# A change to a kernel

A Trainium2 kernel in raw Bass for eight cores. Each change is traced through the code before it is run; then its result is given, and at the end why.

## The inputs

From the reference program:

~~~python
kernel_name = 'mk_prb_d1_jaxref_1024_64761f'
def setup_inputs(seed: int = 0):
    np.random.seed(seed)
    _w = jnp.asarray
    def _L0_attn_setup():
        import jax, jax.numpy as jnp
        import numpy as np
        key = jax.random.key(seed)
        ks = jax.random.split(key, 5)
        B, T, D = (4, 4096, 1024)
        x = jax.random.normal(ks[0], (B, T, D), dtype=jnp.float32)
        Wqkv = jax.random.normal(ks[1], (D, 3 * D), dtype=jnp.float32) * D ** (-0.5)
        bqkv = jax.random.normal(ks[2], (3 * D,), dtype=jnp.float32) * 0.02
        Wout = jax.random.normal(ks[3], (D, D), dtype=jnp.float32) * D ** (-0.5)
        bout = jax.random.normal(ks[4], (D,), dtype=jnp.float32) * 0.02
        return {'x': x, 'Wqkv': Wqkv, 'bqkv': bqkv, 'Wout': Wout, 'bout': bout}
    _L0_attn_in = _L0_attn_setup()
    def _L0_ffn_setup():
        import jax, jax.numpy as jnp
        import numpy as np
        D_IN, D_HID = (1024, 4096)
        def _ternary(key, shape):
            return jax.random.randint(key, shape, -1, 2).astype(jnp.float32)
        def _tlin(x, w, s):
            return jnp.einsum('bsi,oi->bso', x, w) * s
        key = jax.random.key(seed)
        ks = jax.random.split(key, 12)
        inv = lambda fan: 1.0 / np.sqrt(fan).astype(np.float32)
        return {'x': jax.random.normal(ks[0], (4, 2048, D_IN), dtype=jnp.float32), 'w1_w': _ternary(ks[1], (D_HID, D_IN)), 'w1_s': jax.random.uniform(ks[2], (D_HID,), dtype=jnp.float32) * inv(D_IN), 'w2_w': _ternary(ks[3], (D_HID, D_IN)), 'w2_s': jax.random.uniform(ks[4], (D_HID,), dtype=jnp.float32) * inv(D_IN), 'h1_w': _ternary(ks[5], (D_HID, D_HID)), 'h1_s': jax.random.uniform(ks[6], (D_HID,), dtype=jnp.float32) * inv(D_HID), 'h2_w': _ternary(ks[7], (D_HID, D_HID)), 'h2_s': jax.random.uniform(ks[8], (D_HID,), dtype=jnp.float32) * inv(D_HID), 'w3_w': _ternary(ks[9], (D_IN, D_HID)), 'w3_s': jax.random.uniform(ks[10], (D_IN,), dtype=jnp.float32) * inv(D_HID)}
    _L0_ffn_in = _L0_ffn_setup()
    _d = {
        "L0_attn_x": _L0_attn_in["x"],
        "L0_attn_Wqkv": _L0_attn_in["Wqkv"],
        "L0_attn_bqkv": _L0_attn_in["bqkv"],
        "L0_attn_Wout": _L0_attn_in["Wout"],
        "L0_attn_bout": _L0_attn_in["bout"],
        "L0_ffn_w1_w": _L0_ffn_in["w1_w"],
        "L0_ffn_w1_s": _L0_ffn_in["w1_s"],
        "L0_ffn_w2_w": _L0_ffn_in["w2_w"],
        "L0_ffn_w2_s": _L0_ffn_in["w2_s"],
        "L0_ffn_h1_w": _L0_ffn_in["h1_w"],
        "L0_ffn_h1_s": _L0_ffn_in["h1_s"],
        "L0_ffn_h2_w": _L0_ffn_in["h2_w"],
        "L0_ffn_h2_s": _L0_ffn_in["h2_s"],
        "L0_ffn_w3_w": _L0_ffn_in["w3_w"],
        "L0_ffn_w3_s": _L0_ffn_in["w3_s"],
    }
    _x0 = _d["L0_attn_x"]
    _d["L0_attn_x"] = jax.random.normal(jax.random.fold_in(jax.random.key(seed), 1), (4, 4096, 1024), dtype=_x0.dtype)
    del _x0
    return _d
~~~

## The kernel

This version passes the check below. Parts that the changes do not touch are left out, as marked.

~~~python
import numpy as np
import ml_dtypes
import concourse.bass as bass
import concourse.mybir as mybir
from concourse.bass_utils import run_bass_kernel_spmd
from contextlib import ExitStack
F32 = mybir.dt.float32
BF16 = mybir.dt.bfloat16
F16 = mybir.dt.float16
AF = mybir.ActivationFunctionType
ALU = mybir.AluOpType
B, T, D, H = 4, 4096, 1024, 4096
NCORES = 8
TT = 1024
DC = D // 128
HC = H // 128
# ... lines 17 to 22 stand in the diff
OPERAND = [
    {1: 0, 2: 2, 3: 5, 4: 6, 5: 1, 6: 3, 7: 4},
    {1: 7, 2: 9, 3: 10, 4: 3, 5: 8, 6: 0, 7: 1},
# ... lines 26 to 29 left out
NR = 9
class Ring:
# ... lines 32 to 34 left out
    def add(self, key):
        self.at[key] = len(self.items)
        self.items.append(key)
def ring_order():
    ring = Ring()
    for i in range(4):
        for kind in ("k", "q", "v"):
# ... lines 42 to 44 left out
    for t in range(2):
        for u in range(16):
            ring.add(("w1", t, u))
            ring.add(("w2", t, u))
            if t == 0 and u >= WO_FROM:
                ring.add(("wo",) + divmod(u - WO_FROM, 4))
        for g in range(NG):
            for part in ("S1", "A11", "A21", "A22", "A12"):
                ring.add((part, t, g))
# ... lines 54 to 88 stand in the diff
    x_hbm = nc.dram_tensor("x_fm", [D, T], F32, kind="ExternalInput").ap()
    wqkv = nc.dram_tensor("wqkv_t", [12, 128, 2048], F32, kind="ExternalInput").ap()
    wout = nc.dram_tensor("wout_t", [4, 128, 2048], F32, kind="ExternalInput").ap()
    w1 = nc.dram_tensor("w1_t", [16, 128, 2048], F32, kind="ExternalInput").ap()
    w2 = nc.dram_tensor("w2_t", [16, 128, 2048], F32, kind="ExternalInput").ap()
# ... lines 94 to 96 left out
    consts = nc.dram_tensor("consts", [128, 168], F32, kind="ExternalInput").ap()
    ones_h = nc.dram_tensor("ones_bf", [128, 128], BF16, kind="ExternalInput").ap()
# ... lines 99 to 101 left out
    RING = ring_order()
    PLACE, BEFORE = psum_order()
    with ExitStack() as ctx:
        en = ctx.enter_context
        cst = en(nc.sbuf_tensor("cst", [128, 168], F32))
        ones_sb = en(nc.sbuf_tensor("ones_sb", [128, 128], BF16))
        kv_acc = en(nc.sbuf_tensor("kv_acc", [128, 8], F32))
        kvp = en(nc.sbuf_tensor("kvp", [128, 8], F32))
        blk = en(nc.sbuf_tensor("blk", [128, 11 * 8192], F16))
        ring = en(nc.sbuf_tensor("ring", [128, NR * 2048], F16))
        ta = en(nc.sbuf_tensor("ta", [128, 512], F32))
        tb = en(nc.sbuf_tensor("tb", [128, 512], F32))
        tu = en(nc.sbuf_tensor("tu", [128, 512], F32))
        ps = en(nc.psum_tensor("ps", [128, 4096], F32))
        BK, BV, BO, S1C, S2C, H1C, H2C, S3C = 8, 16, 24, 32, 64, 96, 128, 160
        def block(b, lo=0, n=8192):
            return blk[:, b * 8192 + lo:b * 8192 + lo + n]
        def chunk(b, c, n=1):
            return block(b, c * 512, n * 512)
        def f32_at(b, lo, n):
            return block(b, lo // 2, 2 * n).bitcast(F32)
# ... lines 123 to 128 stand in the diff
        rstd_b = f32_at(5, 8192, TT)
        rq_b = f32_at(5, 12288, TT)
        rstdn_b = f32_at(6, 0, TT)
        prod = f32_at(6, 4096, TT)
        qbuf = [block(7), block(8)]
        xn_buf = [block(9), block(10)]
        xo = [f32_at(10, j * 4096, TT) for j in range(4)]
        sil = [ta[:, :].bitcast(F16), tb[:, :].bitcast(F16)]
        pt = [f32_at(1, j * 2048, 512) for j in range(8)]
        ot = [f32_at(3, j * 2048, 512) for j in range(8)]
        quads = blk[:, :].rearrange("p (b c t) -> p b c t", b=11, c=16)
        def rows(buf, c, n=TT):
# ... lines 141 to 156 stand in the diff
        s_save = sem("s_save")
# ... lines 158 to 186 stand in the diff
            t, g = divmod(G, NG)
            layer = 0 if g < 16 else 1 if g < 32 else 2
            return t, layer, g - LAYER_BASE[layer]
# ... lines 190 to 196 left out
            return t * 12 + layer * 4 + q + 1
        def taken(key):
            kind, i, n = key
# ... lines 200 to 210 stand in the diff
                return s_var, i + 1
            if kind == "w1":
                return s_sil, i * HC + n + 1
            if kind == "w2":
                return s_A, i * HC + n + 1
            return s_add, n + 1
# ... lines 217 to 223 stand in the diff
                return s_mm[kind], i * HC + 2 * n + 2
            if kind == "wo":
                return s_wo, i * DC + 2 * n + 2
# ... lines 227 to 230 left out
        count = [0] * NR
        for pos, (kind, _, _) in enumerate(RING.items):
# ... lines 233 to 235 left out
        def landed(eng, key):
            pos = RING.at[key]
            eng.wait_ge(s_w[pos % NR], fills[pos])
            return slot(pos)
        def weight_source(kind, i, n):
            if kind in ("k", "q", "v"):
                return wqkv[{"q": 0, "k": 4, "v": 8}[kind] + n, :, :]
            if kind in ("w1", "w2", "wo"):
                return {"w1": w1, "w2": w2, "wo": wout}[kind][n, :, :]
            quarter = ("A11", "A21", "A22", "A12").index(kind)
            layer, j = where(n)[1:]
            return (h1, h2, w3)[layer][j * 4 + quarter, :, :]
        def pool_program(po):
# ... lines 249 to 254 stand in the diff
                        po.wait_ge(s_S[2], ring_done(pos - NR)[1])
                po.dma_start(out=slot(pos), in_=weight_source(kind, i, n)).then_inc(s_w[pos % NR], 16)
        def out_rows(j, q):
            return j + (4 if q in (21, 22) else 0)
        Y = [(t, j, q) for t in range(2) for j in range(4) for q in (11, 22, 21, 12)]
        Y_AT = {key: n for n, key in enumerate(Y)}
        def y_place(t, j, q):
# ... lines 262 to 279 stand in the diff
                    sp.wait_ge(s_po[n % 4], 16 * (n // 4))
                sp.dma_start(out=xo[n % 4], in_=x_hbm[c * 128:(c + 1) * 128, t * TT:(t + 1) * TT]
                             ).then_inc(s_xo[n % 4], 16)
            for n in range(3):
                load_x(n)
            for n in range(2 * DC):
                t, c = divmod(n, DC)
                sp.wait_ge(s_add, n + 1)
# ... lines 288 to 291 left out
            for j in range(4):
                sp.wait_ge(s_po[j], 64)
            def load_part(n):
                t, j, q = Y[n]
                r, col = y_place(t, j, q)
                sp.dma_start(out=pt[n % 8], in_=part_h[r, col]).then_inc(s_pt[n % 8], 16)
            for t in range(2):
                sp.wait_ge(s_P[7], group_of(t, 1, 15) + 1)
                if t == 0:
                    sp.wait_ge(s_P[2], group_of(0, 1, 15) + 1)
                    sp.dma_start(out=xn_buf[0], in_=xn1_h).then_inc(s_load, 16)
                for n in range(16 * t, 16 * t + 8):
                    load_part(n)
                for n in range(16 * t, 16 * t + 16):
                    _, j, q = Y[n]
                    r, col = y_place(t, j, q)
                    sp.wait_ge(s_y[q], t * 4 + j + 1)
                    sp.dma_start(out=out_h[r, col], in_=ot[n % 8]).then_inc(s_ot[n % 8], 16)
                    if n + 8 < 16 * t + 16:
                        load_part(n + 8)
            for j in range(8):
# ... lines 313 to 323 stand in the diff
                    pe.wait_ge(s_y[11], y_count(last))
# ... lines 325 to 373 stand in the diff
                    pe.wait_ge(s_load, 16)
                for u in range(16):
                    a = landed(pe, ("w1", t, u))
                    b = landed(pe, ("w2", t, u))
# ... lines 378 to 388 stand in the diff
                    if t == 0 and u >= WO_FROM:
                        attention_out(*divmod(u - WO_FROM, 4))
            def attention_out(s, u):
# ... lines 392 to 404 stand in the diff
            def product(k, G, w, first):
                t, layer, j = where(G)
                for kc in range(16):
                    if j == 0 and k in (1, 2, 3):
                        quad = {1: 11, 2: 21, 3: 22}[k]
                        if layer > 0:
                            pe.wait_ge(s_g[quad], t * 32 + LAYER_BASE[layer - 1] + kc + 1)
                        else:
                            pe.wait_ge(s_A, t * HC + 2 * kc + (1 if k == 1 else 2))
                    if j == 0 and k >= 4 and kc % 4 == 0:
                        pe.wait_ge(s_T[{4: 4, 5: 1, 6: 2, 7: 3}[k]], t_count(t, layer, kc // 4))
# ... lines 416 to 419 left out
            def finish(G):
                t, _, g = G // NG, 0, G % NG
# ... lines 422 to 426 left out
            def group(G):
# ... lines 428 to 450 left out
                product(2, G, landed(pe, ("A12", t, g)), False)
                pe.wait_ge(s_b, G + 1)
                pe.wait_ge(s_S[3], G + 1)
# ... lines 454 to 502 stand in the diff
                if t == 1:
                    ac.wait_ge(s_y[21], 4)
                    ac.wait_ge(s_y[12], 4)
                for n in range(HC):
                    v = t * HC + n
# ... lines 508 to 514 stand in the diff
                if layer == 2:
                    return
                n = j if q in (11, 12) else j + 16
                col = (H1C, H2C)[layer] + n
                ac.wait_ge(*after)
                if G == 0 and q == 22:
                    for r in range(4):
                        ac.wait_ge(s_po[r], 64)
                ac.activation(chunk(RESULT[layer][q], j), src, AF.Gelu,
                              scale=cst[:, col:col + 1]).then_inc(s_g[q], 1)
# ... lines 525 to 527 left out
            def group(G):
# ... lines 529 to 532 left out
                ac.wait_ge(s_P[1], G + 1)
                if g > 0:
                    if where(G - 1)[1] < 2:
                        ac.wait_ge(s_g[21], result_count(G - 1))
                    else:
                        ac.wait_ge(s_y[21], y_count(G - 1))
                else:
                    ac.wait_ge(s_A, (t + 1) * HC)
                ac.activation(ta[:, :], bank(1, G), AF.Identity).then_inc(s_a, 1)
# ... lines 542 to 598 stand in the diff
                ve.wait_ge(s_tp, j + 1)
                ve.scalar_tensor_tensor(prod, prod, 1.0, rstdn_b, ALU.mult, ALU.mult,
                                        accum_out=kvp[:, oc:oc + 1]).then_inc(s_tm, 1)
                ve.wait_ge(s_tm, j + 1)
                ve.tensor_add(kv_acc[:, oc:oc + 1], kv_acc[:, oc:oc + 1], kvp[:, oc:oc + 1]).then_inc(s_kv, 1)
            def scale_by_norm(s):
                ve.wait_ge(s_rq, s + 1)
                for oc in range(DC):
                    ve.tensor_mul(rows(qbuf[s], oc), rows(qbuf[s], oc), rq_b).then_inc(s_qs, 1)
            def scale_by_kv():
                ve.wait_ge(s_kv, 4 * DC)
                ve.wait_ge(s_qs, 2 * DC)
                for s in range(2):
                    for oc in range(DC):
                        ve.tensor_scalar(rows(qbuf[s], oc), rows(qbuf[s], oc), kv_acc[:, oc:oc + 1], None,
                                         ALU.mult).then_inc(s_qk, 1)
            def t_sum(n, t, layer, q):
                o = OPERAND[layer]
                count = t_count(t, layer, q)
                if n == 1:
                    out, a, b = o[5], o[5], o[1]
                elif n == 2:
                    ve.wait_ge(s_T[1], count)
                    out, a, b = o[6], o[3], o[5]
                elif n == 3:
                    ve.wait_ge(s_T[2], count)
                    out, a, b = o[7], o[6], o[1]
                else:
                    ve.wait_ge(s_T[2], count)
                    out, a, b = o[4], o[2], o[6]
                ve.tensor_tensor(chunk(out, 4 * q, 4), chunk(a, 4 * q, 4), chunk(b, 4 * q, 4),
                                 ALU.subtract).then_inc(s_T[n], 1)
            def gate(t):
# ... lines 632 to 644 stand in the diff
                    if t == 0 and upper and j < 8:
                        key_value(3, j)
# ... lines 647 to 658 left out
            def attention_out(first):
                for n in range(first, first + 2):
# ... lines 661 to 667 stand in the diff
                if layer < 2:
                    return
                n = Y_AT[(t, j, q)]
                col = S3C + out_rows(j, q)
                ve.wait_ge(*after)
# ... lines 673 to 675 left out
                ve.scalar_tensor_tensor(ot[n % 8], sum_ap, cst[:, col:col + 1], pt[n % 8],
                                        ALU.mult, ALU.add).then_inc(s_y[q], 1)
            def rest_22(G):
# ... lines 679 to 685 left out
                ve.tensor_tensor(tu[:, :], bank(7, G), ta[:, :], ALU.add).then_inc(s_u3, 1)
                ve.wait_ge(s_u3, G + 1)
                ve.tensor_tensor(tu[:, :], bank(5, G), tu[:, :], ALU.add).then_inc(s_c22, 1)
                output(G, 22, tu[:, :], (s_c22, G + 1))
            def rest_21_12(G):
                ve.wait_ge(s_P[4], G + 1)
                ve.tensor_tensor(ta[:, :], bank(4, G), ta[:, :], ALU.add).then_inc(s_c21, 1)
                output(G, 21, ta[:, :], (s_c21, G + 1))
                ve.wait_ge(s_P[3], G + 1)
                ve.tensor_tensor(tb[:, :], bank(3, G), tb[:, :], ALU.add).then_inc(s_c12, 1)
                output(G, 12, tb[:, :], (s_c12, G + 1))
            def group(G):
# ... lines 698 to 706 left out
                ve.tensor_tensor(s1, a21, a22, ALU.add).then_inc(s_S[1], 1)
                a11 = landed(ve, ("A11", t, g))
                ve.wait_ge(s_S[1], G + 1)
                ve.tensor_tensor(a21, a11, a21, ALU.subtract).then_inc(s_S[3], 1)
                ve.wait_ge(s_P[1], G + 1)
                ve.wait_ge(s_S[3], G + 1)
                ve.tensor_tensor(a11, s1, a11, ALU.subtract).then_inc(s_S[2], 1)
# ... lines 714 to 734 left out
                ve.tensor_tensor(tb[:, :], bank(6, G), ta[:, :], ALU.add).then_inc(s_b, 1)
# ... lines 736 to 743 left out
                ve.tensor_tensor(a12, a12, a11, ALU.subtract).then_inc(s_S[4], 1)
# ... lines 745 to 752 left out
                if g == NG - 1:
                    rest_22(G)
# ... lines 755 to 770 stand in the diff
                    group(t * NG + g)
        with nc.Block() as body:
# ... lines 773 to 778 left out
def _prep_shared(inp):
# ... lines 780 to 783 left out
    def halves(w):
        return w.reshape(2, 16, 128, -1).transpose(1, 0, 2, 3).reshape(w.shape)
# ... lines 786 to 801 left out
    consts = np.zeros((128, 168), np.float32)
# ... lines 803 to 834 left out
~~~

## The check

Each version is built for the chip and then run in the instruction-level simulator with its race detector on. The run must end, and the outputs must be finite and agree with the reference within bounds. A version can fail by a data race, a semaphore race, a deadlock, NaN or inf, wrong values, a read of memory that it has not written, or a refusal by the build. The simulator fills memory that was never written with NaN and refuses most reads of bytes that still belong to an earlier tile. The race detector takes semaphore waits and drains, with what follows from them, as order. Queue order serves between TensorE's matmuls and transposes, except in the row-tile case below; on another engine it does not order a compute instruction's write after an earlier compute instruction's read, whatever the distance. It also counts as data races, when nothing orders them, two engines on one PSUM bank and 32-partition quadrant, reads included; two matmuls from different row tiles of one tiling mode into one bank and quadrant; and two Pool instructions in which different Q7 cores both read or both write the same 16 partitions, the cores being counted from each operand's start partition. A wait on an engine's compute instruction covers its earlier compute instructions. Most reads of SBUF or PSUM bytes last written under another tensor's name are refused, padding included.

## Change 1, to the kernel above

~~~diff
--- before.py
+++ after.py
@@ -17,6 +17,9 @@
 EPS = 1e-5
 f32 = np.float32
 TILES = [2, 3, 0, 1]
+PIECES = [(0, 0, 512), (0, 512, 512), (1, 0, 1024), (2, 0, 1024), (3, 0, 1024)]
+QP = (3, 4)
+NORMS = [("k", 0), ("k", 1), ("k", 2), ("k", 3), ("q", 3), ("k", 4), ("q", 4)]
 LAYER_GROUPS = [16, 16, 4]
 LAYER_BASE = [0, 16, 32]
 NG = 36
@@ -54,35 +57,50 @@
     return ring
 def psum_order():
     place, before, last = {}, {}, {}
-    def use(key, p):
-        place[key] = p
-        before[key] = last.get(p)
-        last[p] = key
-    use(("sum", 0, 0), "B")
-    use(("ssq", 0, 0), "C")
-    for i in range(4):
+    def use(key, *banks):
+        place[key] = banks
+        before[key] = []
+        for b in banks:
+            if last.get(b) is not None and last[b] not in before[key]:
+                before[key].append(last[b])
+            last[b] = key
+    def pair(n):
+        return 2 * n, 2 * n + 1
+    def stats(p):
+        half = (p,) if p < 2 else (0, 1)
+        use(("sum", p, 0), *[2 + h for h in half])
+        use(("ssq", p, 0), *[4 + h for h in half])
+    stats(0)
+    for p, (_, lo, n) in enumerate(PIECES):
+        half = (p,) if p < 2 else (0, 1)
         for oc in range(DC):
-            use(("k", i, oc), "DC"[oc % 2])
-        use(("kn", i, 0), "A")
-        if i < 3:
-            use(("sum", i + 1, 0), "B")
-            use(("ssq", i + 1, 0), "C")
-        if i >= 2:
-            for oc in range(DC):
-                use(("q", i, oc), "DBC"[oc % 3])
-            use(("qn", i, 0), "A")
+            if p < 2:
+                use(("k", p, oc), (6, 7, 0, 1)[oc % 4])
+            else:
+                use(("k", p, oc), *pair((3, 0)[oc % 2]))
+            if p < 4 and oc == (3 if p == 0 else 1):
+                stats(p + 1)
+        use(("kn", p, 0), *[4 + h for h in half])
         for oc in range(DC):
-            use(("v", i, oc), "DBCA"[oc % 4])
+            if p in QP:
+                use(("q", p, oc), *pair((3, 0, 1)[oc % 3]))
+        if p in QP:
+            use(("qn", p, 0), 2, 3)
+        for oc in range(DC):
+            if p < 2:
+                use(("v", p, oc), (6, 7, 0, 1)[oc % 4])
+            else:
+                use(("v", p, oc), *pair((3, 0, 2 if p in QP else 1)[oc % 3]))
     for t in range(2):
         for n in range(HC):
-            use(("w1", t, n), "BCDA"[(2 * n) % 4])
-            use(("w2", t, n), "BCDA"[(2 * n + 1) % 4])
+            use(("w1", t, n), *pair((1, 2, 3, 0)[(2 * n) % 4]))
+            use(("w2", t, n), *pair((1, 2, 3, 0)[(2 * n + 1) % 4]))
             if t == 0 and n % 2 and n // 2 >= WO_FROM:
                 m = n - 1 - 2 * WO_FROM
-                use(("wo", 0, m), "BCDA"[m % 4])
-                use(("wo", 0, m + 1), "BCDA"[(m + 1) % 4])
-        use(("st", t, 0), "A")
-        use(("st", t, 1), "B")
+                use(("wo", 0, m), *pair((1, 2, 3, 0)[m % 4]))
+                use(("wo", 0, m + 1), *pair((1, 2, 3, 0)[(m + 1) % 4]))
+        use(("st", t, 0), 0, 1)
+        use(("st", t, 1), 2, 3)
     return place, before
 def build_program():
     nc = bass.Bass("TRN2", target_bir_lowering=False, dynamic_dma_scratch_size=4096)
@@ -123,6 +141,10 @@
         xs = [blk[:, j * 2048:(j + 1) * 2048].bitcast(F32) for j in range(10)]
         xb = [block(2, 4096 + j * 1024, 1024).bitcast(BF16) for j in range(2)]
         sq = [block(2, 6144 + j * 1024, 1024).bitcast(BF16) for j in range(2)]
+        sq_odd = [block(6, 4096 + j * 1024, 1024).bitcast(BF16) for j in range(2)]
+        kp = [block(6, 6144 + j * 1024, 1024).bitcast(BF16) for j in range(2)]
+        kp += [ta[:, :].bitcast(BF16), tb[:, :].bitcast(BF16)]
+        kp_odd = tu[:, :].bitcast(BF16)
         kbuf, vbuf = block(3), block(4)
         tmp_f = f32_at(5, 0, TT)
         u_b = f32_at(5, 4096, TT)
@@ -141,16 +163,24 @@
             return buf[:, c * n:(c + 1) * n]
         def slot(pos, n=2048):
             return ring[:, (pos % NR) * 2048:(pos % NR) * 2048 + n]
-        def wide(p, h=None):
-            base = "ABCD".index(p) * 1024
-            return ps[:, base:base + 1024] if h is None else ps[:, base + h * 512:base + (h + 1) * 512]
+        def area(key):
+            banks = PLACE[key]
+            return ps[:, banks[0] * 512:(banks[-1] + 1) * 512]
+        def halves(key):
+            return [ps[:, b * 512:(b + 1) * 512] for b in PLACE[key]]
+        def seg(ap, p):
+            _, lo, n = PIECES[p]
+            return ap[:, lo:lo + n]
+        def steps(ap, p):
+            _, lo, n = PIECES[p]
+            return [ap[:, c:c + 512] for c in range(lo, lo + n, 512)]
         def bank(k, G):
             n = {1: 0, 2: 0, 6: 1, 7: 1, 4: 1}.get(k, 2 + G % 2)
             return ps[:, n * 512:(n + 1) * 512]
         def sem(name):
             return en(nc.semaphore(name))
-        s_ini = sem("s_ini")
-        s_x = [sem(f"s_x{j}") for j in range(10)]
+        s_ini, s_one = sem("s_ini"), sem("s_one")
+        s_x = [sem(f"s_x{j}") for j in range(14)]
         s_w = [sem(f"s_w{j}") for j in range(NR)]
         s_xo = [sem(f"s_xo{j}") for j in range(4)]
         s_po = [sem(f"s_po{j}") for j in range(4)]
@@ -158,29 +188,40 @@
         s_load = sem("s_load")
         s_pt = [sem(f"s_pt{j}") for j in range(8)]
         s_ot = [sem(f"s_ot{j}") for j in range(8)]
-        s_sum, s_nrm, s_wo = sem("s_sum"), sem("s_nrm"), sem("s_wo")
+        s_sum, s_ssq, s_nrm, s_wo = sem("s_sum"), sem("s_ssq"), sem("s_nrm"), sem("s_wo")
         s_mm = {kind: sem("s_mm_" + kind) for kind in ("k", "q", "v", "w1", "w2")}
         s_P = {k: sem(f"s_P{k}") for k in range(1, 8)}
         s_take = {kind: sem("s_take_" + kind) for kind in ("k", "q", "v")}
-        s_sq, s_u2, s_ln, s_rstd = sem("s_sq"), sem("s_u2"), sem("s_ln"), sem("s_rstd")
+        s_sqx, s_sqk = sem("s_sqx"), sem("s_sqk")
+        s_u2, s_ln, s_rstd = sem("s_u2"), sem("s_ln"), sem("s_rstd")
         s_kln, s_rk, s_qln, s_rq = sem("s_kln"), sem("s_rk"), sem("s_qln"), sem("s_rq")
         s_sil, s_a = sem("s_sil"), sem("s_a")
         s_g = {q: sem(f"s_g{q}") for q in (11, 12, 21, 22)}
         s_set, s_xb, s_mean, s_var, s_ub = sem("s_set"), sem("s_xb"), sem("s_mean"), sem("s_var"), sem("s_ub")
+        s_sqp, s_kp = sem("s_sqp"), sem("s_kp")
         s_na, s_xn, s_tp, s_tm, s_kv = sem("s_na"), sem("s_xn"), sem("s_tp"), sem("s_tm"), sem("s_kv")
         s_qs, s_qk, s_A, s_add = sem("s_qs"), sem("s_qk"), sem("s_A"), sem("s_add")
         s_S = {n: sem(f"s_S{n}") for n in range(1, 5)}
         s_T = {n: sem(f"s_T{n}") for n in range(1, 5)}
         s_b, s_u3, s_c22, s_c21, s_c12 = sem("s_b"), sem("s_u3"), sem("s_c22"), sem("s_c21"), sem("s_c12")
         s_y = {q: sem(f"s_y{q}") for q in (11, 12, 21, 22)}
-        SQ = {}
-        for c in range(DC):
-            SQ[("x", 0, c)] = len(SQ)
-        for i in range(4):
-            for kind, j in (("k", i), ("x", i + 1), ("q", i)):
-                if (kind == "x" and j < 4) or (kind == "q" and i >= 2) or kind == "k":
-                    for c in range(DC):
-                        SQ[(kind, j, c)] = len(SQ)
+        X_FILL = {}
+        count = [0] * 10
+        for p in range(5):
+            for c in range(DC):
+                if p < 2:
+                    X_FILL[(p, c)] = (c - c % 2 if p else 10 + c // 2), 16
+                    count[c] = 16 * (c % 2 == 0)
+                else:
+                    j = ((p - 1) * DC + c) % 10
+                    count[j] += 16
+                    X_FILL[(p, c)] = j, count[j]
+        def x_slot(p, c):
+            return xs[(PIECES[p][0] * DC + c) % 10]
+        def x_landed(eng, p, c):
+            j, value = X_FILL[(p, c)]
+            eng.wait_ge(s_x[j], value)
+            return seg(x_slot(p, c), p)
         def group_of(t, layer, j):
             return t * NG + LAYER_BASE[layer] + j
         def where(G):
@@ -200,11 +241,11 @@
             if kind in ("k", "v"):
                 return s_take[kind], i * DC + n + 1
             if kind == "q":
-                return s_take["q"], (i - 2) * DC + n + 1
+                return s_take["q"], (i - 3) * DC + n + 1
             if kind == "kn":
                 return s_kln, i + 1
             if kind == "qn":
-                return s_qln, i - 1
+                return s_qln, i - 2
             if kind == "sum":
                 return s_mean, i + 1
             if kind == "ssq":
@@ -217,7 +258,7 @@
         def ring_done(pos):
             kind, i, n = RING.items[pos]
             if kind in ("k", "v"):
-                return s_mm[kind], i * DC + 2 * n + 2
+                return s_mm[kind], (i + 1) * DC + 2 * n + 2
             if kind == "q":
                 return s_mm["q"], (i - 2) * DC + 2 * n + 2
             if kind in ("w1", "w2"):
@@ -249,6 +290,10 @@
             for pos, (kind, i, n) in enumerate(RING.items):
                 if kind == "S1":
                     continue
+                if pos == 0:
+                    po.wait_ge(s_x[11], 16)
+                if pos == 2:
+                    po.wait_ge(s_x[4], 16)
                 if pos >= NR:
                     po.wait_ge(*ring_done(pos - NR))
                     if RING.items[pos - NR][0] == "S1":
@@ -262,18 +307,29 @@
             r, col = out_rows(j, q), t * TT + (512 if q in (12, 22) else 0)
             return slice(r * 128, (r + 1) * 128), slice(col, col + 512)
         def sp_program(sp):
-            sp.dma_start(out=cst[:, :], in_=consts).then_inc(s_ini, 16)
-            sp.dma_start(out=ones_sb[:, :], in_=ones_h).then_inc(s_ini, 16)
-            for n in range(4 * DC):
-                i, c = divmod(n, DC)
-                if n >= 10:
-                    sp.wait_ge(s_xn, n - 9)
-                sp.dma_start(out=xs[n % 10], in_=x_hbm[c * 128:(c + 1) * 128, TILES[i] * TT:(TILES[i] + 1) * TT]
-                             ).then_inc(s_x[n % 10], 16)
-            sp.wait_ge(s_xn, 4 * DC)
+            sp.dma_start(out=ones_sb[:, :], in_=ones_h).then_inc(s_one, 16)
+            for p in range(2):
+                if p == 1:
+                    sp.dma_start(out=cst[:, :], in_=consts).then_inc(s_ini, 16)
+                    sp.wait_ge(s_x[12], 16)
+                t0 = TILES[0] * TT + p * 512
+                for c in range(0, DC, 2):
+                    sp.dma_start(out=blk[:, c * 2048:(c + 2) * 2048].bitcast(F32).rearrange("p (c t) -> p c t", c=2)
+                                 [:, :, p * 512:(p + 1) * 512],
+                                 in_=x_hbm[c * 128:(c + 2) * 128, t0:t0 + 512].rearrange("(c p) t -> p c t", c=2)
+                                 ).then_inc(s_x[X_FILL[(p, c)][0]], 16)
+            for p in range(2, 5):
+                i = PIECES[p][0]
+                for c in range(DC):
+                    n = i * DC + c
+                    if n >= 10:
+                        sp.wait_ge(s_xn, n - 9 + DC)
+                    sp.dma_start(out=xs[n % 10], in_=x_hbm[c * 128:(c + 1) * 128, TILES[i] * TT:(TILES[i] + 1) * TT]
+                                 ).then_inc(s_x[n % 10], 16)
+            sp.wait_ge(s_xn, 5 * DC)
             sp.dma_start(out=xn1_h, in_=xn_buf[1]).then_inc(s_save, 16)
             sp.wait_ge(s_save, 16)
-            sp.wait_ge(s_mm["v"], 4 * DC)
+            sp.wait_ge(s_mm["v"], 5 * DC)
             def load_x(n):
                 t, c = divmod(n, DC)
                 if n >= 4:
@@ -313,11 +369,11 @@
                 sp.wait_ge(s_ot[j], 64)
         def pe_program(pe):
             def room(key):
-                if BEFORE[key] is not None:
-                    if BEFORE[key][0] == "st":
-                        products_taken(BEFORE[key])
+                for old in BEFORE[key]:
+                    if old[0] == "st":
+                        products_taken(old)
                     else:
-                        pe.wait_ge(*taken(BEFORE[key]))
+                        pe.wait_ge(*taken(old))
             def products_taken(key):
                 last = group_of(key[1], 2, 3)
                 if key[2] == 0:
@@ -325,49 +381,53 @@
                     pe.wait_ge(s_c21, last + 1)
                 else:
                     pe.wait_ge(s_c12, last + 1)
-            def norm_mm(p, key, first, last):
-                n = SQ[key]
-                pe.wait_ge(s_sq, n + 1)
-                for h in range(2):
-                    m = pe.matmul(wide(p, h), ones_sb[:, :], sq[n % 2][:, h * 512:(h + 1) * 512],
-                                  start=first, stop=last)
+            def stat_pair(p, j):
+                J = p * 4 + j
+                if j == 0:
+                    room(("sum", p, 0))
+                    room(("ssq", p, 0))
+                pe.wait_ge(s_xb, J + 1)
+                for out, src in zip(halves(("sum", p, 0)), steps(xb[J % 2], p)):
+                    m = pe.matmul(out, ones_sb[:, :], src, start=(j == 0), stop=(j == 3))
+                m.then_inc(s_sum, 1)
+                pe.wait_ge(s_sqp, J + 1)
+                for out, src in zip(halves(("ssq", p, 0)), steps(sq[J % 2], p)):
+                    m = pe.matmul(out, ones_sb[:, :], src, start=(j == 0), stop=(j == 3))
+                m.then_inc(s_ssq, 1)
+            def norm_pair(kind, p, j):
+                key = (kind + "n", p, 0)
+                if j == 0:
+                    room(key)
+                J = NORMS.index((kind, p)) * 4 + j
+                pe.wait_ge(s_kp, J + 1)
+                for out, src in zip(halves(key), steps(kp[j], p)):
+                    m = pe.matmul(out, ones_sb[:, :], src, start=(j == 0), stop=(j == 3))
                 m.then_inc(s_nrm, 1)
-            def stats(i):
-                room(("sum", i, 0))
-                room(("ssq", i, 0))
-                for c in range(DC + 2):
-                    if c >= 2:
-                        norm_mm("C", ("x", i, c - 2), c == 2, c == DC + 1)
-                    if c < DC:
-                        k = i * DC + c
-                        pe.wait_ge(s_xb, k + 1)
-                        for h in range(2):
-                            m = pe.matmul(wide("B", h), ones_sb[:, :], xb[k % 2][:, h * 512:(h + 1) * 512],
-                                          start=(c == 0), stop=(c == DC - 1))
-                        m.then_inc(s_sum, 1)
-            def proj(kind, i, normed):
-                xn = xn_buf[i % 2]
-                if normed:
-                    room((kind + "n", i, 0))
-                for u in range(4):
-                    w = landed(pe, (kind, i, u))
-                    for jo in range(2):
-                        oc = 2 * u + jo
-                        p = PLACE[(kind, i, oc)]
-                        room((kind, i, oc))
-                        for kc in range(DC):
-                            if oc == 0 and kind == "k":
-                                pe.wait_ge(s_xn, i * DC + kc + 1)
-                            for h in range(2):
-                                m = pe.matmul(wide(p, h), w[:, kc * 256 + jo * 128:kc * 256 + (jo + 1) * 128],
-                                              rows(xn, kc)[:, h * 512:(h + 1) * 512],
-                                              start=(kc == 0), stop=(kc == DC - 1))
-                        m.then_inc(s_mm[kind], 1)
-                        if normed and oc >= 2:
-                            norm_mm("A", (kind, i, oc - 2), oc == 2, False)
-                if normed:
-                    norm_mm("A", (kind, i, DC - 2), False, False)
-                    norm_mm("A", (kind, i, DC - 1), False, True)
+            def out_tile(kind, p, oc):
+                i = PIECES[p][0]
+                w = landed(pe, (kind, i, oc // 2))
+                room((kind, p, oc))
+                for kc in range(DC):
+                    if oc == 0 and kind == "k":
+                        pe.wait_ge(s_xn, p * DC + kc + 1)
+                    lo = kc * 256 + oc % 2 * 128
+                    for out, src in zip(halves((kind, p, oc)), steps(rows(xn_buf[i % 2], kc), p)):
+                        m = pe.matmul(out, w[:, lo:lo + 128], src, start=(kc == 0), stop=(kc == DC - 1))
+                m.then_inc(s_mm[kind], 1)
+            def first_tiles():
+                for oc in range(4):
+                    room(("k", 0, oc))
+                w = [landed(pe, ("k", 0, oc // 2)) for oc in range(4)]
+                for kc in range(DC):
+                    if kc in (3, 5, 7):
+                        stat_pair(1, kc // 2 - 1)
+                    pe.wait_ge(s_xn, kc + 1)
+                    for oc in range(4):
+                        lo = kc * 256 + oc % 2 * 128
+                        m = pe.matmul(halves(("k", 0, oc))[0], w[oc][:, lo:lo + 128],
+                                      steps(rows(xn_buf[0], kc), 0)[0], start=(kc == 0), stop=(kc == DC - 1))
+                        if kc == DC - 1:
+                            m.then_inc(s_mm["k"], 1)
             def hidden1(t):
                 xn = xn_buf[0]
                 if t == 1:
@@ -378,11 +438,11 @@
                     for jo in range(2):
                         n = 2 * u + jo
                         for kind, w in (("w1", a), ("w2", b)):
-                            p = PLACE[(kind, t, n)]
+                            p = halves((kind, t, n))
                             room((kind, t, n))
                             for kc in range(DC):
                                 for h in range(2):
-                                    m = pe.matmul(wide(p, h), w[:, kc * 256 + jo * 128:kc * 256 + (jo + 1) * 128],
+                                    m = pe.matmul(p[h], w[:, kc * 256 + jo * 128:kc * 256 + (jo + 1) * 128],
                                                   rows(xn, kc)[:, h * 512:(h + 1) * 512],
                                                   start=(kc == 0), stop=(kc == DC - 1))
                             m.then_inc(s_mm[kind], 1)
@@ -392,13 +452,13 @@
                 w = landed(pe, ("wo", s, u))
                 for jo in range(2):
                     n = s * DC + 2 * u + jo
-                    p = PLACE[("wo", 0, n)]
+                    p = halves(("wo", 0, n))
                     room(("wo", 0, n))
                     for kc in range(DC):
                         if u == 0 and jo == 0:
                             pe.wait_ge(s_qk, s * DC + kc + 1)
                         for h in range(2):
-                            m = pe.matmul(wide(p, h), w[:, kc * 256 + jo * 128:kc * 256 + (jo + 1) * 128],
+                            m = pe.matmul(p[h], w[:, kc * 256 + jo * 128:kc * 256 + (jo + 1) * 128],
                                           rows(qbuf[s], kc)[:, h * 512:(h + 1) * 512],
                                           start=(kc == 0), stop=(kc == DC - 1))
                     m.then_inc(s_wo, 1)
@@ -454,49 +514,82 @@
                 product(7, G, slot(RING.at[("A21", t, g)]), False)
                 if g == NG - 1:
                     finish(G)
-            pe.wait_ge(s_ini, 32)
-            stats(0)
-            for i in range(4):
-                proj("k", i, True)
-                if i < 3:
-                    stats(i + 1)
-                if i >= 2:
-                    proj("q", i, True)
-                proj("v", i, False)
+            pe.wait_ge(s_one, 16)
+            for j in range(4):
+                stat_pair(0, j)
+            first_tiles()
+            stat_pair(1, 3)
+            for oc in range(4, DC):
+                out_tile("k", 0, oc)
+            for oc in range(DC):
+                out_tile("v", 0, oc)
+                if oc >= 4:
+                    norm_pair("k", 0, oc - 4)
+            for p in range(1, 5):
+                for oc in range(DC):
+                    out_tile("k", p, oc)
+                    if p < 4 and oc % 2:
+                        stat_pair(p + 1, oc // 2)
+                normed = "k"
+                if p in QP:
+                    for oc in range(DC):
+                        out_tile("q", p, oc)
+                        if oc < 4:
+                            norm_pair("k", p, oc)
+                    normed = "q"
+                for oc in range(DC):
+                    out_tile("v", p, oc)
+                    if oc < 4:
+                        norm_pair(normed, p, oc)
             for t in range(2):
                 hidden1(t)
                 for g in range(NG):
                     group(t * NG + g)
         def act_program(ac):
-            def square(key, src_ap, after):
-                n = SQ[key]
-                ac.wait_ge(*after)
-                if n >= 2:
-                    ac.wait_ge(s_nrm, n - 1)
-                ac.activation(sq[n % 2], src_ap, AF.Square).then_inc(s_sq, 1)
-            def stats(i):
-                for c in range(DC):
-                    k = i * DC + c
-                    square(("x", i, c), xb[k % 2], (s_xb, k + 1))
-                ac.wait_ge(s_mean, i + 1)
-                ac.activation(u_b, tmp_f, AF.Square).then_inc(s_u2, 1)
-                ac.wait_ge(s_var, i + 1)
-                ac.activation(rstd_b, rstd_b, AF.Ln, bias=f32(EPS)).then_inc(s_ln, 1)
-                ac.wait_ge(s_ln, i + 1)
-                ac.activation(rstd_b, rstd_b, AF.Exp, scale=f32(-0.5)).then_inc(s_rstd, 1)
-            def take(kind, i, dst, bias0):
-                for oc in range(DC):
-                    value = (i - 2 if kind == "q" else i) * DC + oc + 1
-                    if kind in ("k", "v") and i > 0:
-                        ac.wait_ge(s_tp, (i - 1) * DC + oc + 1)
-                    ac.wait_ge(s_mm[kind], value)
-                    ac.activation(rows(dst, oc), wide(PLACE[(kind, i, oc)]), AF.Identity,
-                                  bias=cst[:, bias0 + oc:bias0 + oc + 1]).then_inc(s_take[kind], 1)
-                    if kind != "v":
-                        square((kind, i, oc), rows(dst, oc), (s_take[kind], value))
-            def inverse_norm(key, dst, s_mid, s_out, value):
-                ac.wait_ge(s_nrm, SQ[key] + 1)
-                ac.activation(dst, wide("A"), AF.Ln).then_inc(s_mid, 1)
+            def square_x(p, c):
+                J = p * 4 + c // 2
+                src = x_landed(ac, p, c)
+                if c % 2 == 0 and J >= 2:
+                    ac.wait_ge(s_ssq, J - 1)
+                out = sq_odd[J % 2] if c % 2 else sq[J % 2]
+                ac.activation(seg(out, p), src, AF.Square).then_inc(s_sqx, 1)
+            def rstd(p):
+                mean, r, u = seg(tmp_f, p), seg(rstd_b, p), seg(u_b, p)
+                ac.wait_ge(s_mean, p + 1)
+                ac.activation(u, mean, AF.Square).then_inc(s_u2, 1)
+                ac.wait_ge(s_var, p + 1)
+                ac.activation(r, r, AF.Ln, bias=f32(EPS)).then_inc(s_ln, 1)
+                ac.wait_ge(s_ln, p + 1)
+                ac.activation(r, r, AF.Exp, scale=f32(-0.5)).then_inc(s_rstd, 1)
+            def take(kind, p, oc):
+                i = PIECES[p][0]
+                dst, bias0, value = {"k": (kbuf, BK, p * DC + oc + 1), "v": (vbuf, BV, p * DC + oc + 1),
+                                     "q": (qbuf[i - 2], 0, (p - 3) * DC + oc + 1)}[kind]
+                dst = seg(rows(dst, oc), p)
+                if kind != "q" and i > 0:
+                    ac.wait_ge(s_tp, (i - 1) * DC + oc + 1)
+                ac.wait_ge(s_mm[kind], value)
+                ac.activation(dst, area((kind, p, oc)), AF.Identity,
+                              bias=cst[:, bias0 + oc:bias0 + oc + 1]).then_inc(s_take[kind], 1)
+                if kind == "v":
+                    return
+                n, j = NORMS.index((kind, p)), oc // 2
+                if oc % 2 == 0 and n > 0:
+                    ac.wait_ge(s_nrm, n * 4 + j - 3)
+                if oc % 2 and n * 4 + j > 0:
+                    ac.wait_ge(s_kp, n * 4 + j)
+                ac.wait_ge(s_take[kind], value)
+                ac.activation(seg(kp_odd if oc % 2 else kp[j], p), dst, AF.Square).then_inc(s_sqk, 1)
+            def inverse_norm(kind, p):
+                dst, s_mid, s_out, value = {"k": (rstdn_b, s_kln, s_rk, p + 1),
+                                            "q": (rq_b, s_qln, s_rq, p - 2)}[kind]
+                dst = seg(dst, p)
+                if kind == "k" and p > 1:
+                    ac.wait_ge(s_kv, PIECES[p][0] * DC)
+                if kind == "q" and p > 3:
+                    ac.wait_ge(s_qs, DC)
+                ac.wait_ge(s_nrm, NORMS.index((kind, p)) * 4 + 4)
+                ac.activation(dst, area((kind + "n", p, 0)), AF.Ln).then_inc(s_mid, 1)
                 ac.wait_ge(s_mid, value)
                 ac.activation(dst, dst, AF.Exp, scale=f32(-0.5)).then_inc(s_out, 1)
             def gate(t):
@@ -508,7 +601,7 @@
                     ac.wait_ge(s_mm["w1"], v + 1)
                     if n > 1:
                         ac.wait_ge(s_A, v - 1)
-                    ac.activation(sil[n % 2], wide(PLACE[("w1", t, n)]), AF.Silu,
+                    ac.activation(sil[n % 2], area(("w1", t, n)), AF.Silu,
                                   scale=cst[:, S1C + n:S1C + n + 1]).then_inc(s_sil, 1)
             def results(G, q, src, after):
                 t, layer, j = where(G)
@@ -542,57 +635,84 @@
                 if g > 0:
                     results(G - 1, 12, tb[:, :], (s_c12, G))
                 results(G, 11, bank(1, G), (s_P[2], G + 1))
-            ac.wait_ge(s_ini, 32)
-            stats(0)
-            for i in range(4):
-                take("k", i, kbuf, BK)
-                if i > 0:
-                    ac.wait_ge(s_kv, i * DC)
-                inverse_norm(("k", i, DC - 1), rstdn_b, s_kln, s_rk, i + 1)
-                if i < 3:
-                    stats(i + 1)
-                if i >= 2:
-                    take("q", i, qbuf[i - 2], 0)
-                    if i == 3:
-                        ac.wait_ge(s_qs, DC)
-                    inverse_norm(("q", i, DC - 1), rq_b, s_qln, s_rq, i - 1)
-                take("v", i, vbuf, BV)
+            for c in range(DC):
+                square_x(0, c)
+            rstd(0)
+            for c in range(DC):
+                square_x(1, c)
+            ac.wait_ge(s_ini, 16)
+            for oc in range(DC):
+                if oc == 4:
+                    rstd(1)
+                take("k", 0, oc)
+            for oc in range(DC):
+                take("v", 0, oc)
+            inverse_norm("k", 0)
+            for p in range(1, 5):
+                for oc in range(DC):
+                    take("k", p, oc)
+                    if p < 4:
+                        square_x(p + 1, oc)
+                if p < 4:
+                    rstd(p + 1)
+                normed = "k"
+                if p in QP:
+                    for oc in range(DC):
+                        take("q", p, oc)
+                        if oc == 4:
+                            inverse_norm("k", p)
+                    normed = "q"
+                for oc in range(DC):
+                    take("v", p, oc)
+                    if oc == 4:
+                        inverse_norm(normed, p)
             for t in range(2):
                 gate(t)
                 for g in range(NG):
                     group(t * NG + g)
         def dve_program(ve):
-            def stats(i):
-                for c in range(DC):
-                    k = i * DC + c
-                    ve.wait_ge(s_x[k % 10], 16 * (k // 10 + 1))
-                    if k >= 2:
-                        ve.wait_ge(s_sum, k - 1)
-                        ve.wait_ge(s_sq, SQ[("x",) + divmod(k - 2, DC)] + 1)
-                    ve.tensor_copy(xb[k % 2], xs[k % 10]).then_inc(s_xb, 1)
-                ve.wait_ge(s_nrm, SQ[("x", i, DC - 1)] + 1)
-                if i:
-                    ve.wait_ge(s_xn, i * DC)
-                ve.tensor_scalar(tmp_f, wide("B"), float(1.0 / D), None, ALU.mult).then_inc(s_mean, 1)
-                ve.wait_ge(s_u2, i + 1)
-                ve.scalar_tensor_tensor(rstd_b, wide("C"), float(1.0 / D), u_b,
+            def stat_pair(p, j):
+                J = p * 4 + j
+                a = x_landed(ve, p, 2 * j)
+                b = x_landed(ve, p, 2 * j + 1)
+                if J >= 2:
+                    ve.wait_ge(s_sum, J - 1)
+                ve.tensor_tensor(seg(xb[J % 2], p), a, b, ALU.add).then_inc(s_xb, 1)
+                ve.wait_ge(s_sqx, p * DC + 2 * j + 2)
+                ve.tensor_tensor(seg(sq[J % 2], p), seg(sq[J % 2], p), seg(sq_odd[J % 2], p),
+                                 ALU.add).then_inc(s_sqp, 1)
+            def norm_pair(kind, p, j):
+                n = NORMS.index((kind, p))
+                ve.wait_ge(s_sqk, n * DC + 2 * j + 2)
+                ve.tensor_tensor(seg(kp[j], p), seg(kp[j], p), seg(kp_odd, p), ALU.add).then_inc(s_kp, 1)
+            def rstd(p):
+                mean, r, u = seg(tmp_f, p), seg(rstd_b, p), seg(u_b, p)
+                ve.wait_ge(s_sum, p * 4 + 4)
+                if p:
+                    ve.wait_ge(s_xn, p * DC)
+                ve.tensor_scalar(mean, area(("sum", p, 0)), float(1.0 / D), None, ALU.mult).then_inc(s_mean, 1)
+                ve.wait_ge(s_ssq, p * 4 + 4)
+                ve.wait_ge(s_u2, p + 1)
+                ve.scalar_tensor_tensor(r, area(("ssq", p, 0)), float(1.0 / D), u,
                                         ALU.mult, ALU.subtract).then_inc(s_var, 1)
-                ve.wait_ge(s_rstd, i + 1)
-                ve.tensor_mul(u_b, tmp_f, rstd_b).then_inc(s_ub, 1)
-                ve.wait_ge(s_ub, i + 1)
-                if i >= 2:
-                    ve.wait_ge(s_mm["v"], (i - 1) * DC)
-                for c in range(DC):
-                    k = i * DC + c
-                    ve.tensor_mul(xs[k % 10], xs[k % 10], rstd_b).then_inc(s_na, 1)
-                    ve.wait_ge(s_na, k + 1)
-                    ve.tensor_tensor(rows(xn_buf[i % 2], c), xs[k % 10], u_b, ALU.subtract).then_inc(s_xn, 1)
+                ve.wait_ge(s_rstd, p + 1)
+                ve.tensor_mul(u, mean, r).then_inc(s_ub, 1)
+                ve.wait_ge(s_ub, p + 1)
+                if p >= 3:
+                    ve.wait_ge(s_mm["v"], (p - 1) * DC)
+            def normalise(p, c):
+                k = p * DC + c
+                a = seg(x_slot(p, c), p)
+                ve.tensor_mul(a, a, seg(rstd_b, p)).then_inc(s_na, 1)
+                ve.wait_ge(s_na, k + 1)
+                ve.tensor_tensor(seg(rows(xn_buf[PIECES[p][0] % 2], c), p), a, seg(u_b, p),
+                                 ALU.subtract).then_inc(s_xn, 1)
             def key_value(i, oc):
                 j = i * DC + oc
                 if oc == 0:
-                    ve.wait_ge(s_rk, i + 1)
-                ve.wait_ge(s_take["k"], j + 1)
-                ve.wait_ge(s_take["v"], j + 1)
+                    ve.wait_ge(s_rk, i + 2)
+                ve.wait_ge(s_take["k"], j + 1 + DC)
+                ve.wait_ge(s_take["v"], j + 1 + DC)
                 if j:
                     ve.wait_ge(s_tm, j)
                 ve.tensor_mul(prod, rows(kbuf, oc), rows(vbuf, oc)).then_inc(s_tp, 1)
@@ -632,13 +752,12 @@
                 for n in range(HC):
                     v = t * HC + n
                     j, upper = divmod(n, 2)
-                    p = PLACE[("w2", t, n)]
                     ve.wait_ge(s_mm["w2"], v + 1)
                     ve.wait_ge(s_sil, v + 1)
                     o = OPERAND[0]
                     two = (o[2], o[3]) if upper else (o[1], o[5])
                     ve.scalar_tensor_tensor(quads[:, two[0]:two[1] + 1:two[1] - two[0], j, :],
-                                            wide(p).rearrange("p (h t) -> p h t", h=2),
+                                            area(("w2", t, n)).rearrange("p (h t) -> p h t", h=2),
                                             cst[:, S2C + n:S2C + n + 1],
                                             sil[n % 2].rearrange("p (h t) -> p h t", h=2),
                                             ALU.mult, ALU.mult).then_inc(s_A, 1)
@@ -661,7 +780,7 @@
                     ve.wait_ge(s_wo, n + 1)
                     ve.wait_ge(s_xo[n % 4], 16 * (n // 4 + 1))
                     c = n % DC
-                    ve.scalar_tensor_tensor(xo[n % 4], wide(PLACE[("wo", 0, n)]), cst[:, BO + c:BO + c + 1],
+                    ve.scalar_tensor_tensor(xo[n % 4], area(("wo", 0, n)), cst[:, BO + c:BO + c + 1],
                                             xo[n % 4], ALU.add, ALU.add).then_inc(s_add, 1)
             def output(G, q, sum_ap, after):
                 t, layer, j = where(G)
@@ -755,16 +874,36 @@
                     rest_21_12(G)
             ve.memset(kv_acc[:, :], 0.0).then_inc(s_set, 1)
             ve.wait_ge(s_set, 1)
-            ve.wait_ge(s_ini, 32)
-            stats(0)
-            for i in range(4):
-                if i < 3:
-                    stats(i + 1)
-                if i >= 2:
-                    scale_by_norm(i - 2)
-                if i < 3:
-                    for oc in range(DC):
-                        key_value(i, oc)
+            for j in range(4):
+                stat_pair(0, j)
+            rstd(0)
+            for c in range(DC):
+                normalise(0, c)
+                if c % 2:
+                    stat_pair(1, c // 2)
+            rstd(1)
+            for c in range(DC):
+                normalise(1, c)
+                if c % 2:
+                    norm_pair("k", 0, c // 2)
+            for p in range(1, 5):
+                for oc in range(DC):
+                    if p > 1:
+                        key_value(p - 2, oc)
+                    if oc % 2:
+                        if p < 4:
+                            stat_pair(p + 1, oc // 2)
+                        norm_pair("k", p, oc // 2)
+                if p < 4:
+                    rstd(p + 1)
+                for c in range(DC):
+                    if p < 4:
+                        normalise(p + 1, c)
+                    if p in QP and c % 2:
+                        norm_pair("q", p, c // 2)
+                if p in QP:
+                    scale_by_norm(p - 3)
+            ve.wait_ge(s_ini, 16)
             for t in range(2):
                 gate(t)
                 for g in range(NG):
~~~

### Trace

1. Hunks in order.
 - Constants: `PIECES` splits the first tile into two 512-column halves; `QP`, `NORMS` give norm order.
 - `psum_order`: keys now own bank numbers, with lists in `BEFORE`.
 - Buffers: `sq_odd` and `kp[0:2]` in block 6, `kp[2:4]` in `ta`/`tb`, `kp_odd` in `tu`.
 - Helpers: `area`, `halves`, `seg`, `steps`.
 - Semaphores: `s_one`, 14 `s_x`, `s_ssq`, `s_sqx`, `s_sqk`, `s_sqp`, `s_kp`; `s_sq` and `SQ` go; `X_FILL` added.
 - `taken`, `ring_done`: counts shift by one piece.
 - Pool: two waits on `s_x`. SP: paired half-tile loads, `cst` later.
 - PE: `stat_pair`, `norm_pair`, `out_tile`, `first_tiles`. ACT: `square_x`, `rstd`, `take`, `inverse_norm`. DVE: matching pair adds and `normalise`.

2. Space. `f32_at` halves its byte offset, so in block 6 `rstdn_b` holds elements 0–2047 and `prod` 2048–4095. `sq_odd` holds 4096–6143 and `kp[0:2]` 6144–8191: disjoint. `ta` as BF16 is 1024 elements, enough for one `kp`. `xs[9]` ends at element 20480, exactly where `xb[0]` begins. No overlap.

3. Loads. For p=0, `s_x[10..13]` reach 16. For p=1, c=0 and 1 share `s_x[0]`, and `count[0]`=16, `count[1]`=0. At p=2, c=2 lands in slot 0 with value 32 and c=3 in slot 1 with 16; SP's n=10 and n=11 increment those. Is slot 0 free by then? `sp.wait_ge(s_xn, n - 9 + DC)` gives 9 at n=10, which is `normalise(1, 0)`, the last use of slot 0. For n=18 it gives 17, `normalise(2, 0)`, the last use of slot 8. ACT's reads precede through `s_sqx`, `s_sqp`, `s_ssq`. The slots close.

4. Pool. `po.wait_ge(s_x[11], 16)` and `po.wait_ge(s_x[4], 16)` wait on SP loads that need no weight before them. SP's own `s_x[12]` wait follows the load that raises it. No cycle starts here. `cst` is first read in ACT's `take`, after `ac.wait_ge(s_ini, 16)`; DVE waits before the gate; PE waits `s_one` for `ones_sb`.

5. PSUM. Piece 0 has sum in bank 2, ssq in 4, k in 6,7,0,1; `stats(1)` uses 3 and 5; `kn(0)` takes bank 4 after ssq 0. `stats(2)` takes 2,3 and 4,5, waiting for `kn(0)` by `s_kln` 1. Piece 3's q at oc=2 uses 2,3 and waits `s_mean` 5. Piece 4's q at oc=2 waits `s_qln` 1, which `taken` gives as i−2 with i=3. PE's use order matches. The accumulation groups interleaved in `first_tiles` sit in four distinct banks, so one group's start does not clear another's bits; the Trainium skill's PSUM page gives the clear as one bank by the written quadrants.

6. PE and DVE at the start. DVE runs `normalise(0, c)` and, at odd c, `stat_pair(1, c // 2)`. At c=5, J=6 and `ve.wait_ge(s_sum, 5)` needs PE's `stat_pair(1, 0)`, issued at kc=3 after `s_xn` 3: reachable. J=7 needs `s_sum` 6, from kc=5: reachable. PE's `stat_pair(1, 3)` follows `first_tiles`. So `s_sum` and `s_ssq` can reach 8.

7. ACT at the start. After `square_x(1, ·)` it runs
 `if oc == 4: rstd(1)` and `take("k", 0, oc)`.
 - oc=0: n=0, j=0; no `s_kp` or `s_nrm` wait; `kp[0]` is written.
 - oc=1: `if oc % 2 and n * 4 + j > 0` is 0, so no wait; `kp_odd` is written; `s_sqk` is 2.
 - oc=2: j=1, even, n=0; no wait; `kp[1]` is written; `s_sqk` 3.
 - oc=3: j=1, odd, 0·4+1 > 0, so `ac.wait_ge(s_kp, 1)`. This protects the single `kp_odd` until DVE has added pair 0.
 Who raises `s_kp` to 1, and when?

8. The only increment of `s_kp` is in DVE's `norm_pair`. Its first call is in
 `rstd(1)`
 `for c in range(DC): normalise(1, c); if c % 2: norm_pair("k", 0, c // 2)`
 and so comes after `rstd(1)` in DVE's stream. DVE's `rstd(1)` does `.then_inc(s_mean, 1)` to 2, waits `s_ssq` 8 (step 6), then `ve.wait_ge(s_u2, p + 1)`, that is `s_u2` ≥ 2.
 The only increment of `s_u2` is ACT's `rstd`. `rstd(0)` brought it to 1. ACT's `rstd(1)` stands at oc == 4, behind `take("k", 0, 3)`.

9. The cycle: ACT at oc=3 waits for `s_kp` 1; DVE raises it only after passing `s_u2` 2; ACT raises `s_u2` to 2 only after oc=3. Could ACT skip ahead? The wait and `rstd(1)` sit in one engine's instruction stream; the Trainium skill's PSUM page calls the ScalarE and VectorE queues strict FIFO, so neither overtakes its own wait. Could oc=3 avoid the wait? `NORMS.index(("k", 0))` is 0 and oc // 2 is 1, so the condition is true. No engine but DVE touches `s_kp`. The stall holds on every schedule.

10. Remaining places. In pieces 1 to 4 the order is different: DVE runs `norm_pair("k", p, oc // 2)` inside the k loop, before `rstd(p + 1)`, and ACT runs all eight takes before `rstd(p + 1)`; no such cycle. For `kp[j]`, `s_nrm` ≥ n·4+j−3 is exactly PE's read of the previous use. `key_value(0, 0)` waits `s_rk` 2 and takes 9, the second half of the first tile. `inverse_norm("k", 2)` waits `s_kv` 8, raised in DVE's p=2 loop. `sil[0]` over `ta` follows `inverse_norm("q", 4)`, which waits for all norm reads.

11. Could something earlier fail? Accesses before the stall are ordered by `s_x`, `s_sqx`, `s_sqp`, `s_xb`, `s_one` and `s_ini`, and operands are legal: one PSUM tensor input per VectorE instruction, SBUF inputs all from partition 0. The step 9 cycle is certain and met in the first projection, so the forecast is a hang: ACT stuck on `s_kp`, DVE on `s_u2`, PE then starving.

Verdict before the run: it deadlocks (chance of passing: 3 in 100).

### Result

The version deadlocked.

~~~text
DeadlockException: Deadlock detected!
simulate(): machine quiescent with 5 timeline(s) still parked — deadlock:
  Core 0: ACT waits for DVE, DVE waits for ACT.
  Core 0: ACT is stuck at I-17139 (EventSemaphore, just before kernel.py:582): s_kp (Sem191) is 0 and must be >= 1. DVE I-14004 (TensorTensor, kernel.py:687) would add 1, but comes 12 instructions after I-13992, where DVE is stuck; 27 more instructions would add to it.
  Core 0: DVE is stuck at I-13992 (EventSemaphore, just before kernel.py:696): s_u2 (Sem172) is 1 and must be >= 2. ACT I-17143 (Activation, kernel.py:559) would add 1, but comes 4 instructions after I-17139, where ACT is stuck; 3 more instructions would add to it.
  Core 0: PL is stuck at I-18579 (EventSemaphore, just before kernel.py:301): s_mm_k (Sem155) is 8 and must be >= 10. PE I-504 (Matmult, kernel.py:415) would add 1, but comes 105 instructions after I-399, where PE is stuck; 31 more instructions would add to it.
  Core 0: SP is stuck at I-59 (EventSemaphore, just before kernel.py:327): s_xn (Sem193) is 8 and must be >= 9. DVE I-13999 (TensorTensor, kernel.py:708) would add 1, but comes 7 instructions after I-13992, where DVE is stuck; 31 more instructions would add to it.
  Core 0: PE is stuck at I-399 (EventSemaphore, just before kernel.py:415): s_take_k (Sem167) is 4 and must be >= 5. ACT I-17149 (Activation, kernel.py:572) would add 1, but comes 10 instructions after I-17139, where ACT is stuck; 35 more instructions would add to it.
~~~

## Trying a fix

Step 9 holds: ACT I-17139 is the `s_kp` ≥ 1 wait in `take("k", 0, 3)`, DVE I-13992 the `s_u2` ≥ 2 wait in `rstd(1)`. The added `if oc == 4:` places ACT's `rstd(1)` one take too late; it must precede take 3, keeping the `kp_odd` guard.

~~~diff
--- before.py
+++ after.py
@@ -643,5 +643,5 @@
             ac.wait_ge(s_ini, 16)
             for oc in range(DC):
-                if oc == 4:
+                if oc == 3:
                     rstd(1)
                 take("k", 0, oc)
~~~

Before take 3, `rstd(1)` needs only `s_mean` 2 and `s_var` 2. Sixteen `square_x` calls have been issued and `first_tiles` needs no take, so `s_sum` and `s_ssq` reach 8. DVE then normalises channels 0 and 1, finds `s_sqk` 2 and raises `s_kp`. Counts and buffers stay unchanged. Later pieces, recounted, show no cycle; the remaining risk is a race or a numeric error beyond the first piece that the hang hid. Chance of passing: 88 in 100.

The patched version passed the check.

The run confirms that the patch cures the cycle and that it hid no second fault in the simulator; the patched version was not run on a chip. Take 3 of the first piece now stands behind ACT's `rstd(1)`. The cause's "must precede take 3" is too strong: DVE's `norm_pair("k", 0, 0)` before its `rstd(1)` would also serve. The forecast's "needs only" omits `s_ln` 2, and `s_sqk` is 3 there, not 2, since takes 0 to 2 precede ACT's `rstd(1)` and the square of take 3 waits for `s_kp`.

## Why change 1 failed

The deciding rule comes from code and message: an engine cannot issue past its own unmet wait, so a release that stands behind such a wait never comes. The Trainium skill's PSUM page calls these two queues strict FIFO, so a chip would hang too (not run). Before the change `take` had no `s_kp` wait and no `kp_odd`: its squares went through `sq`, released by PE's `s_nrm`, so no take waited for DVE's pair add.

The trace in hindsight. The forecast was right, and steps 7 to 9 decided it.

Step 5 is false in "sit in four distinct banks": besides the k groups in banks 6, 7, 0 and 1, `stat_pair(1, ...)` opens groups in banks 3 and 5 inside `first_tiles`, so six groups sit in six banks. They are still distinct, so its conclusion stands. Step 9 is false as written in "No engine but DVE touches `s_kp`": ACT's `take` and PE's `norm_pair` wait on it. Only DVE raises it, which is all that the step needs. Step 11's list of ordering semaphores is incomplete: PE's reads of `xn_buf` are ordered by `s_xn`, and ACT's reads of the k banks by `s_mm["k"]`. The deadlock does not turn on it.

The patched version keeps the slot, PSUM and later-piece code of steps 2 to 6 and 10, and met no fault in the simulator. No deciding step rested on left-out lines.

To carry over. When a scratch buffer shared by two engines gets a wait for its consumer, check that no release the wait counts on lies, in the consumer's own stream, behind a step that needs, directly or through other engines, an instruction that the waiting engine issues after that wait.
